# A change to a kernel

A Trainium2 kernel in raw Bass. Each change is traced through the code before it is run; then its result is given, and at the end why.

## The inputs

From the reference program:

~~~python
kernel_name = 'mk_vit_tower_cls_d2_tok_img768_r4_91ecee'
~~~

The reference program's inputs, by name, type and shape:

~~~text
x: float32 [32, 3, 64, 64]
cls_tok: float32 [1, 1, 192]
L0_tok_W: float32 [192, 768]
L0_attn_e: float32 [2, 512, 192]
L0_attn_p: float32 [2, 512, 192]
L0_attn_ln_w: float32 [192]
L0_attn_W_qk: float32 [12, 192]
L0_attn_W_o: float32 [192, 2304]
L0_attn_wte: float32 [50257, 192]
L0_ffn_attn_q: float32 [4, 192, 768]
L0_ffn_attn_k: float32 [4, 192, 768]
L0_ffn_attn_v: float32 [4, 192, 768]
L0_ffn_attn_o: float32 [4, 768, 192]
L0_ffn_ffn_wi: float32 [4, 192, 768]
L0_ffn_ffn_wo: float32 [4, 768, 192]
L0_ffn_ln1: float32 [4, 192]
L0_ffn_ln2: float32 [4, 192]
L0_ffn_ln_f: float32 [192]
L0_ffn_rel_emb: float32 [32, 12]
L0_ffn_gate_w: float32 [2, 192, 8]
L0_ffn_moe_w1: float32 [2, 8, 192, 768]
L0_ffn_moe_w2: float32 [2, 8, 768, 192]
L1_attn_A_real: float32 [64]
L1_attn_A_imag: float32 [64]
L1_attn_B: float32 [64, 192]
L1_attn_C: float32 [192, 64]
L1_ffn_wr: float32 [16, 192]
L1_ffn_w1: float32 [16, 768, 192]
L1_ffn_b1: float32 [16, 768]
L1_ffn_w2: float32 [16, 192, 768]
L1_ffn_b2: float32 [16, 192]
~~~

## The kernel

This version passes the check below. Parts that the changes do not touch are left out, as marked.

~~~python
from contextlib import ExitStack
import numpy as np
import concourse.bass as bass
from concourse import mybir
F32 = mybir.dt.float32
U32 = mybir.dt.uint32
ALU = mybir.AluOpType
ACT = mybir.ActivationFunctionType
AX = mybir.AxisListType
BATCH, SEQ, D = 32, 17, 192
TOK = BATCH * SEQ
IMGS = 7
TT = IMGS * SEQ
NT = 5
TPAD = NT * TT
LAST = TOK - (NT - 1) * TT
KD = D // 2
CH = TOK // 2
H = 12
DK = 64
HD = H * DK
FF = 768
FT = FF // 128
E0, E1 = 8, 16
LAYERS = 4
NPIX = 768
VOCAB = 50257
WROWS = 14
WCH = VOCAB // 128 // WROWS
WTAIL = VOCAB - WCH * WROWS * 128
WBUF = 4
W_PE = range(5, 8)
W_DVE = [j for j in range(WCH) if j not in W_PE]
NEG = -1.0e30
DT = 0.01
NSTATE = 64
def rows(g):
    return TT if g < NT - 1 else LAST
class Chain:
    def __init__(self, eng, sem):
        self.eng, self.sem, self.base, self.n = eng, sem, 0, 0
    def link(self, ins):
        self.n += 1
        ins.then_inc(self.sem, 1)
        self.eng.wait_ge(self.sem, self.base + self.n)
def build(nc, xst, w_tok, k2, cls, wte_main, wte_tail, ln_w, wqk, wot, causal, nreg, clsmask,
# ... lines 47 to 49 left out
    with ctx:
        def sb(name, shape, dt=F32):
            return ctx.enter_context(nc.sbuf_tensor(name, shape, dt))
        def sem(name):
            return ctx.enter_context(nc.semaphore(name))
        ps = ctx.enter_context(nc.psum_tensor("ps", [128, 8, 512], F32))
        res = sb("res", [TT, NT, D])
        hid = sb("hid", [TT, NT, D])
        xs = sb("xs", [TT, NT, D])
        xT = sb("xT", [KD, 2, TPAD])
        idn = sb("idn", [128, 128])
        mask_sb = sb("mask_sb", [TT, TT])
        biasM = sb("biasM", [TT, 12, TT])
        lnw_sb = sb("lnw_sb", [KD, 2, 1])
        ln1_sb = sb("ln1_sb", [KD, 2, LAYERS])
        ln2_sb = sb("ln2_sb", [KD, 2, LAYERS])
        lnc = [sb(f"lnc{i}", [KD, 2, 1]) for i in range(2)]
        idle = sb("idle", [TT, 1])
        stats = sb("stats", [TT, NT, 6])
        mv = sb("mv", [TT, NT, 2])
        rstd = sb("rstd", [TT, NT])
        mhalf = sb("mhalf", [TT, NT])
        prob = [sb(f"prob{i}", [TT, 12, TT]) for i in range(2)]
# ... lines 73 to 79 left out
        def w_part(i, *shape):
            n = shape[1] * shape[2]
            return wreg[0:shape[0], i:i + n].rearrange("p (a b) -> p a b", a=shape[1]), i + n
# ... lines 83 to 148 left out
        s_wot = sem("wot_in")
        wte_used = sem("wte_summed_dve")
        wte_used_pe = sem("wte_summed_pe")
        pe_sum_out = sem("pe_sum_out")
        zeroed = sem("zeroed")
        xp_ready = sem("xp_ready")
        fold_ready = sem("fold_ready")
        fold_out = sem("fold_out")
        tok_ready = sem("tok_ready")
        tok_out = sem("tok_out")
        n_stats = sem("norm_stats")
        n_rstd = sem("norm_rstd")
        n_scaled = sem("norm_scaled")
        n_T = sem("norm_transposed")
        n_outA = sem("norm_out_act")
        n_outD = sem("norm_out_dve")
        qs_ready = sem("qs_ready")
        a_s = sem("a_scores")
        a_masked = sem("a_masked")
        a_exp = sem("a_exp")
# ... lines 169 to 176 left out
        r_out = sem("rel_out")
# ... lines 178 to 203 left out
        o_ready = sem("o_ready")
        o_out = sem("o_out")
# ... lines 206 to 208 left out
        y_out = sem("y_out")
# ... lines 210 to 223 left out
        p_chain = sem("pool_chain")
        fin = sem("fin")
        s_out = sem("out_stored")
        N_CONST = 15
        SCALE = 1.0 / float(np.sqrt(np.float32(D)))
        NORM_L = 3
        NORM_F = NORM_L + 2 * LAYERS
        def pos(h):
            return 6 * (h % 2) + h // 2
        block = ctx.enter_context(nc.Block())
        @block.sync
        def _(sp):
            sp.dma_start(wtok_sb[:, :, :], w_tok).then_inc(s_in, 16)
# ... lines 237 to 245 left out
            for dst, src in small:
                sp.dma_start(dst, src).then_inc(s_const, 16)
            for j in range(WCH):
                if j == 2:
                    sp.dma_start(wot_sb, wot).then_inc(s_wot, 16)
                if j >= WBUF:
                    if j - WBUF in W_PE:
# ... lines 253 to 256 left out
                if j == 6:
                    for dst, src in ((lnf_sb[:, :], ln_f.to_broadcast([TT, D])),
                                     (wr_sb[:, :, :], wr), (b2_sb[:, :], b2), (bt_sb[:, :, :], bt),
                                     (ct_sb[:, :], ct)):
                        sp.dma_start(dst, src).then_inc(s_cn2, 16)
            sp.wait_ge(zeroed, 2)
            sp.dma_start(part[0:WTAIL, len(W_DVE), :], wte_tail).then_inc(s_wtail, 16)
            sp.wait_ge(rbc_ready, 1)
            for L in range(LAYERS):
                lp, odd = divmod(L, 2)
                def load(dst, src, arrived, used, count):
                    if L:
                        sp.wait_ge(used, count)
                    sp.dma_start(dst, src[L]).then_inc(arrived, 16)
                load(wq_sb[:, :, :], wq, w_in["wq"], qk_ready, 12 * L)
                load(wk_sb[:, :, :], wk, w_in["wk"], qk_ready, 12 * L)
# ... lines 273 to 277 left out
                if odd:
# ... lines 279 to 281 left out
                    with sp.Fori(0, E0 // 2) as ep:
                        for u in range(2):
                            e = E0 * lp + 2 * ep + u
                            sp.wait_ge(up_ready[u], FT * (5 * lp + 1 + ep))
                            sp.dma_start(ew1_sb[u], ew1[bass.ds(e, 1)].rearrange("a p k f -> (a p) k f")).then_inc(e1_in[u], 16)
                            sp.wait_ge(down_ready[u], NT * (5 * lp + 1 + ep))
                            sp.dma_start(ew2_sb[u], ew2[bass.ds(e, 1)].rearrange("a p k f -> (a p) k f")).then_inc(e2_in[u], 16)
            with sp.Fori(0, E1 // 2) as ep:
                for u in range(2):
                    e = 2 * E0 + 2 * ep + u
                    sp.wait_ge(up_ready[u], FT * (5 * LAYERS // 2 + ep))
                    sp.dma_start(ew1_sb[u], ew1[bass.ds(e, 1)].rearrange("a p k f -> (a p) k f")).then_inc(e1_in[u], 16)
                    sp.wait_ge(down_ready[u], NT * (5 * LAYERS // 2 + ep))
                    sp.dma_start(eb1_sb[u][:, :], eb1[bass.ds(2 * ep + u, 1)].rearrange("a p f -> (a p) f")).then_inc(eb_in[u], 16)
                    sp.dma_start(ew2_sb[u], ew2[bass.ds(e, 1)].rearrange("a p k f -> (a p) k f")).then_inc(e2_in[u], 16)
            sp.wait_ge(fin, 1)
            for g in range(NT):
# ... lines 299 to 301 left out
        def _(pool):
            link = Chain(pool, p_chain)
            def norm_rstd(n):
                pool.wait_ge(n_stats, n + 1)
                nc.gpsimd.tensor_tensor(rstd[:, :], rstd[:, :], mhalf[:, :], ALU.pow).then_inc(n_rstd, 1)
            nc.gpsimd.memset(xp[:, :, :], 0.0).then_inc(zeroed, 1)
            nc.gpsimd.memset(part[:, len(W_DVE), :], 0.0).then_inc(zeroed, 1)
            nc.gpsimd.memset(mhalf[:, :], -0.5).then_inc(zeroed, 1)
            nc.gpsimd.memset(onesv[:, :], 1.0 / VOCAB).then_inc(zeroed, 1)
            nc.gpsimd.memset(ones[:, :], 1.0).then_inc(zeroed, 1)
            pool.wait_ge(s_in, 48)
            pool.wait_ge(zeroed, 5)
            for m in range(6):
                nc.gpsimd.tensor_copy(
# ... lines 316 to 318 left out
            norm_rstd(1)
            pool.wait_ge(s_const, 16 * N_CONST)
            pool.wait_ge(xp_ready, 6)
            for g in range(NT):
                if g == 0:
                    pool.wait_ge(n_outA, NT)
                    pool.wait_ge(n_outD, NT)
                if g == 1:
                    pool.wait_ge(r_ready, 1)
                if g >= 2:
                    pool.wait_ge(a_s, g - 1)
                for k in range(2):
                    nc.gpsimd.tensor_tensor(
                        qs[g % 2][:, k, :, :],
                        xT[:, k, g * TT:(g + 1) * TT].unsqueeze(1).to_broadcast([KD, H, TT]),
                        wqk_sb[:, k, :].unsqueeze(2).to_broadcast([KD, H, TT]), ALU.mult).then_inc(qs_ready, 1)
            pool.wait_ge(r_out, 1)
            for h in range(H):
                last = nc.gpsimd.tensor_tensor(
# ... lines 338 to 340 left out
                last.then_inc(biasm_ready, 1)
            pool.wait_ge(biasm_ready, H)
            pool.wait_ge(a_s, NT)
            for n, room in enumerate((kT[0][64:128, :, :], kT[1][0:64, :, :], qT[:, :, TOK:TPAD],
                                      kT[0][0:64, :, TOK:TPAD], kT[1][64:128, :, TOK:TPAD])):
                nc.gpsimd.memset(room, 0.0).then_inc(zero_kv, 1)
                pool.wait_ge(zero_kv, n + 1)
            norm_rstd(2)
            with pool.Fori(0, LAYERS) as L:
                norm_rstd(NORM_L + 2 * L)
                norm_rstd(NORM_L + 1 + 2 * L)
            for n in range(NORM_F, NORM_F + 3):
                norm_rstd(n)
        @block.scalar
        def _(act):
            def norm_out(v, col=None):
                for g in range(NT):
                    act.wait_ge(n_T, NT * v + g + 1)
                    src = ps[0:KD, 4 + g % 2, 0:TT]
                    dst = xT[:, 0, g * TT:(g + 1) * TT]
                    if col is None:
                        nc.scalar.activation(dst, src, ACT.Copy).then_inc(n_outA, 1)
                    else:
                        nc.scalar.activation(dst, src, ACT.Copy, scale=col[:, 0, :]).then_inc(n_outA, 1)
            def exps(i, scale):
                for h in range(H):
                    last = nc.scalar.activation(prob[i][:, pos(h), :], prob[i][:, pos(h), :], ACT.Exp,
                                                bias=nmx[i][:, h:h + 1], scale=scale,
                                                accum_out=rsum[i][:, h:h + 1])
                return last
            for f in range(6):
                act.wait_ge(fold_ready, f + 1)
                nc.scalar.activation(wfold[:, f, :], ps[:, f % 4, 0:D],
                                     ACT.Copy).then_inc(fold_out, 1)
            act.wait_ge(wte_used_pe, len(W_PE))
            nc.scalar.activation(pe_sum[:, :], ps[0:1, 0, 0:2 * D], ACT.Copy).then_inc(pe_sum_out, 1)
            act.wait_ge(s_const, 16 * N_CONST)
            norm_out(0, lnw_sb)
            for g in range(NT):
                act.wait_ge(a_masked, g + 1)
                exps(g % 2, SCALE).then_inc(a_exp, 1)
                for b in range(6):
                    act.wait_ge(a_p, 6 * g + b + 1)
                    nc.scalar.activation(po_sb[:, 2 * b:2 * b + 2, :].rearrange("p h d -> p (h d)"),
                                         ps[0:TT, 6 + b % 2, 0:2 * D], ACT.Copy).then_inc(a_pout, 1)
                for r in range(3):
                    act.wait_ge(a_T, 3 * g + r + 1)
                    nc.scalar.activation(probT[:, 4 * r:4 * r + 4, :].rearrange("p h t -> p (h t)"),
                                         ps[0:TT, 4 + r % 2, 0:4 * TT], ACT.Copy).then_inc(a_Tout, 1)
            act.wait_ge(avg_T, 1)
            nc.scalar.activation(avgB[:, :, :], ps[0:KD, 4, 0:2 * TT].rearrange("p (k t) -> p k t", k=2),
                                 ACT.Copy).then_inc(avg_out, 1)
            def hidden_out(j, u, func, bias=None):
                for f in range(FT):
                    act.wait_ge(up_ready[u], FT * j + f + 1)
                    b = 0.0 if bias is None else bias[:, f:f + 1]
                    nc.scalar.activation(hidden[u][:, f, :].rearrange("p (c n) -> p c n", c=2),
                                         ps[:, 2 * (f % 2):2 * (f % 2) + 2, 0:CH], func, bias=b).then_inc(hid_out, 1)
            act.wait_ge(zero_kv, 5)
            with act.Fori(0, LAYERS // 2) as lp:
                for odd in range(2):
                    L = 2 * lp + odd
                    norm_out(1 + 2 * L, lnc[0])
                    for m in range(6):
                        act.wait_ge(qk_ready, 12 * L + 2 * m + 1)
                        nc.scalar.activation(qT[:, m, 0:TOK].rearrange("p (c n) -> p c n", c=2),
                                             ps[:, 0:2, 0:CH], ACT.Copy).then_inc(q_out, 1)
                    for g in range(0, NT, 2):
                        act.wait_ge(v_ready, NT * L + g + 1)
                        nc.scalar.activation(v_sb[:, g, :].rearrange("p (c n) -> p c n", c=2),
                                             ps[0:TT, 4:6, 0:HD // 2], ACT.Copy).then_inc(v_outA, 1)
                    for g in range(-2, NT):
                        if g >= 0:
                            act.wait_ge(ctx_ready, NT * L + g + 1)
                            if g >= 1:
                                act.wait_ge(o_ready, NT * L + g)
                            nc.scalar.activation(
                                ctxT[:, :, :].rearrange("p m t -> p (m t)")[:, 0:4 * TT], ps[:, 6, 0:4 * TT],
                                ACT.Copy)
                            nc.scalar.activation(
                                ctxT[:, :, :].rearrange("p m t -> p (m t)")[:, 4 * TT:], ps[:, 7, 0:2 * TT],
                                ACT.Copy).then_inc(ctx_out, 1)
                        if g + 2 < NT:
                            act.wait_ge(s_max, NT * L + g + 3)
                            exps(g % 2, 1.0).then_inc(e_ready, 1)
                    norm_out(2 + 2 * L, lnc[1])
                    if odd:
                        act.wait_ge(g_mx, lp + 1)
                        nc.scalar.activation(gsm[:, 1, :], gsm[:, 0, :], ACT.Exp).then_inc(g_exp, 1)
                    hidden_out(5 * lp, odd, ACT.Relu)
                with act.Fori(0, E0 // 2) as ep:
                    for u in range(2):
                        hidden_out(5 * lp + 1 + ep, u, ACT.Gelu)
            norm_out(1 + 2 * LAYERS)
            norm_out(2 + 2 * LAYERS)
            act.wait_ge(g_mx, LAYERS // 2 + 1)
            for g in range(NT):
                nc.scalar.activation(cw[:, g, :], logit[:, g, :], ACT.Exp, bias=gsm[:, 0, g:g + 1],
                                     accum_out=gsm[:, 1, g:g + 1]).then_inc(g_exp, 1)
            act.wait_ge(cwT_ready, NT)
            nc.scalar.activation(cwT[:, 0:4 * TT], ps[0:E1, 2, 0:4 * TT], ACT.Copy).then_inc(cwT_out, 1)
            nc.scalar.activation(cwT[:, 4 * TT:], ps[0:E1, 3, 0:TT], ACT.Copy).then_inc(cwT_out, 1)
            with act.Fori(0, E1 // 2) as ep:
                for u in range(2):
                    act.wait_ge(eb_in[u], 16 * (ep + 1))
                    hidden_out(5 * LAYERS // 2 + ep, u, ACT.Gelu, eb1_sb[u])
        @block.vector
        def _(dve):
            chain = Chain(dve, d_chain)
            link = chain.link
            V = nc.vector
            def layer_norm(n, src, dst, eps, signal):
                for g in range(NT):
                    last = V.bn_stats(stats[:, g, :], src[:, g, :])
# ... lines 455 to 457 left out
                link(last)
                V.tensor_scalar(rstd[:, :], mv[:, :, 1], eps, None, ALU.add).then_inc(n_stats, 1)
                dve.wait_ge(n_rstd, n + 1)
                for g in range(NT):
                    ins = V.tensor_scalar(dst[:, g, :], src[:, g, :], mv[:, g, 0:1], rstd[:, g:g + 1],
                                          ALU.subtract, ALU.mult)
                    if signal:
                        ins.then_inc(n_scaled, 1)
                    elif g == NT - 1:
                        link(ins)
            def t5_norm(n, src, dst, signal):
                for g in range(NT):
                    last = V.tensor_tensor_reduce(out=dst[:, g, :], in0=src[:, g, :], in1=src[:, g, :], scale=1.0 / D,
                                                  scalar=0.0, op0=ALU.mult, op1=ALU.add, accum_out=mv[:, g, 1:2])
                link(last)
                V.tensor_scalar(rstd[:, :], mv[:, :, 1], 1e-6, None, ALU.add).then_inc(n_stats, 1)
                dve.wait_ge(n_rstd, n + 1)
                for g in range(NT):
                    ins = V.tensor_scalar(dst[:, g, :], src[:, g, :], rstd[:, g:g + 1], None, ALU.mult)
                    if signal:
                        ins.then_inc(n_scaled, 1)
                    elif g == NT - 1:
                        link(ins)
            def norm_out(v, col=None):
                for g in range(NT):
                    dve.wait_ge(n_T, NT * v + g + 1)
                    src = ps[0:KD, 6 + g % 2, 0:TT]
                    dst = xT[:, 1, g * TT:(g + 1) * TT]
                    if col is None:
                        V.tensor_copy(dst, src).then_inc(n_outD, 1)
                    else:
                        V.tensor_scalar(dst, src, col[:, 1, :], None, ALU.mult).then_inc(n_outD, 1)
            dve.wait_ge(s_const, 16 * N_CONST)
            c = lambda i: lam[:, i:i + 1]
# ... lines 492 to 510 left out
            def sum_wte(j):
                dve.wait_ge(s_wte[j % WBUF], 16 * (j // WBUF + 1))
                V.tensor_reduce(part[:, W_DVE.index(j), :], wte_sb[:, j % WBUF, :, :].rearrange("p r d -> p d r"),
                                AX.X, ALU.add).then_inc(wte_used, 1)
            for j in W_DVE[:5]:
                sum_wte(j)
            for g in range(NT):
                dve.wait_ge(tok_ready, g + 1)
                V.scalar_tensor_tensor(
                    out=res[:, g, :], in0=cls_sb[:, :], scalar=cmask_sb[:, 0:1],
                    in1=ps[0:TT, 4 + g % 4, 0:D], op0=ALU.mult, op1=ALU.add).then_inc(tok_out, 1)
            dve.wait_ge(tok_out, NT)
            layer_norm(0, res, xs, 1e-5, False)
            layer_norm(1, xs, xs, 1e-5, True)
            norm_out(0, lnw_sb)
            dve.wait_ge(r_ready, 1)
            V.tensor_copy(R_sb[:, :, :].rearrange("p t h -> p (t h)"), ps[0:TT, 7, 0:SEQ * H]).then_inc(r_out, 1)
            def masked_max0(g):
                i = g % 2
                dve.wait_ge(a_s, g + 1)
                if g >= 2:
                    dve.wait_ge(a_T, 3 * (g - 1))
                link(V.tensor_tensor(
                    prob[i][:, :, :].rearrange("p (c h) t -> p c h t", c=4),
                    ps[0:TT, 0:4, 0:3 * TT].rearrange("p c (h t) -> p c h t", h=3),
                    mask_sb[:, :].unsqueeze(1).unsqueeze(1).to_broadcast([TT, 4, 3, TT]), ALU.add))
                link(V.tensor_reduce(mx[i][:, :].rearrange("p (h c) -> p c h", c=2),
                                     prob[i][:, :, :].rearrange("p (c h) t -> p c h t", c=2), AX.X, ALU.max))
                V.tensor_scalar(nmx[i][:, :], mx[i][:, :], -SCALE, None, ALU.mult).then_inc(a_masked, 1)
            later = iter(W_DVE[5:])
            masked_max0(0)
            for g in range(NT):
                i = g % 2
                sum_wte(next(later))
                dve.wait_ge(a_exp, g + 1)
                link(V.reciprocal(rinv[:, :], rsum[i][:, :]))
                link(V.tensor_scalar(rinv[:, :], rinv[:, :], nreg_sb[:, 0:1], None, ALU.mult))
# ... lines 548 to 555 left out
                dve.wait_ge(a_y, g + 1)
                V.tensor_tensor(res[:, g, :], res[:, g, :], ps[0:TT, 5, 0:D], ALU.add).then_inc(a_yout, 1)
            for j in later:
                sum_wte(j)
            dve.wait_ge(wte_used, len(W_DVE))
            dve.wait_ge(s_wtail, 16)
            link(V.tensor_reduce(psum_all[:, :], part[:, :, :].rearrange("p j d -> p d j"), AX.X, ALU.add))
            dve.wait_ge(pe_sum_out, 1)
            link(V.tensor_tensor(psum_all[0:1, :], psum_all[0:1, :], pe_sum[:, 0:D], ALU.add))
            V.tensor_tensor(psum_all[0:1, :], psum_all[0:1, :], pe_sum[:, D:2 * D], ALU.add).then_inc(avg_sum, 1)
            dve.wait_ge(rbc_ready, 1)
            dve.wait_ge(a_yout, NT)
# ... lines 568 to 574 left out
            def gate_weights(v, width):
                for g in range(NT):
                    link(V.tensor_scalar(cwb[:, 0:width], iota_sb[:, 0:width], idf[:, g, 0:1], gsm[:, 2, g:g + 1],
                                         ALU.is_equal, ALU.mult))
                    link(V.tensor_scalar(cw[:, g, 0:width], iota_sb[:, 0:width], idf[:, g, 1:2], gsm[:, 3, g:g + 1],
                                         ALU.is_equal, ALU.mult))
                    ins = V.tensor_tensor(cw[:, g, 0:width], cw[:, g, 0:width], cwb[:, 0:width], ALU.add)
                    if g == NT - 1:
                        ins.then_inc(cw_ready, 1)
                        dve.wait_ge(cw_ready, v + 1)
                    else:
                        link(ins)
            def top2(src, width):
                V.memset(idle[:, :], 0.0)
                for g in range(NT):
                    last = V.max(top[:, g, :], src[:, g, 0:width])
                link(last)
                V.memset(idle[:, :], 0.0)
                for g in range(NT):
                    last = V.max_index(idx[:, g, :], top[:, g, :], src[:, g, 0:width])
                link(last)
                link(V.tensor_copy(idf[:, :, :], idx[:, :, 0:2]))
            def layer(lp, odd, base, per):
                L = 2 * lp + odd
                chain.base, chain.n = base, 0
                for w, src in enumerate((ln1_sb, ln2_sb)):
                    last = V.tensor_copy(lnc[w][:, :, :], src[:, :, bass.ds(L, 1)])
                link(last)
                t5_norm(NORM_L + 2 * L, hid, xs, True)
                norm_out(1 + 2 * L, lnc[0])
                for m in range(6):
                    dve.wait_ge(qk_ready, 12 * L + 2 * m + 2)
                    V.tensor_copy(kT[0][0:64, m, 0:TOK].rearrange("p (c n) -> p c n", c=2), ps[0:64, 2:4, 0:CH])
                    V.tensor_copy(kT[1][64:128, m, 0:TOK].rearrange("p (c n) -> p c n", c=2),
                                  ps[64:128, 2:4, 0:CH]).then_inc(k_out, 1)
                for g in range(1, NT, 2):
# ... lines 611 to 613 left out
                def masked_max(g):
                    i = g % 2
                    dve.wait_ge(s_ready, NT * L + g + 1)
                    ins = V.tensor_tensor(
                        prob[i][:, :, :].rearrange("p (c h) t -> p c (h t)", c=4), ps[0:TT, 0:4, 0:3 * TT],
                        biasM[:, :, :].rearrange("p (c h) t -> p c (h t)", c=4), ALU.add)
                    ins.then_inc(s_masked, 1)
                    dve.wait_ge(s_masked, NT * L + g + 1)
                    link(V.tensor_reduce(mx[i][:, :].rearrange("p (h c) -> p c h", c=2),
                                         prob[i][:, :, :].rearrange("p (c h) t -> p c h t", c=2), AX.X, ALU.max))
                    V.tensor_scalar(nmx[i][:, :], mx[i][:, :], -1.0, None, ALU.mult).then_inc(s_max, 1)
                def add_o(g):
                    dve.wait_ge(o_ready, NT * L + g + 1)
                    V.tensor_tensor(hid[:, g, :], hid[:, g, :], ps[0:TT, 7, 0:D], ALU.add).then_inc(o_out, 1)
                def normalise(g):
                    i = g % 2
                    dve.wait_ge(e_ready, NT * L + g + 1)
                    link(V.reciprocal(rinv[:, :], rsum[i][:, :]))
                    V.tensor_tensor(prob[i][:, :, :].rearrange("p (c h) t -> p c h t", c=2),
                                    prob[i][:, :, :].rearrange("p (c h) t -> p c h t", c=2),
                                    rinv[:, :].rearrange("p (h c) -> p c h", c=2).unsqueeze(3).to_broadcast([TT, 2, 6, TT]),
                                    ALU.mult).then_inc(p_ready, 1)
                masked_max(0)
                masked_max(1)
                normalise(0)
                for g in range(NT):
                    for r in range(3):
                        if r == 2 and g >= 1:
                            add_o(g - 1)
                        dve.wait_ge(at_ready, 3 * (NT * L + g) + r + 1)
                        V.tensor_copy(probT[:, 4 * r:4 * r + 4, :].rearrange("p h t -> p (h t)"),
                                      ps[0:TT, 4 + (15 * odd + 3 * g + r) % 2, 0:4 * TT]).then_inc(at_out, 1)
                    if g + 1 < NT:
                        normalise(g + 1)
                    if g + 2 < NT:
                        masked_max(g + 2)
                add_o(NT - 1)
                dve.wait_ge(o_out, NT * (L + 1))
                t5_norm(NORM_L + 1 + 2 * L, hid, xs, True)
                norm_out(2 + 2 * L, lnc[1])
                if odd:
                    dve.wait_ge(lg_ready, lp + 1)
                    V.tensor_copy(logit[:, :, 0:E0], ps[0:TT, 7, 0:NT * E0].rearrange(
                        "p (g e) -> p g e", g=NT)).then_inc(lg_out, 1)
                    dve.wait_ge(lg_out, lp + 1)
                    top2(logit, E0)
                    V.tensor_tensor(gsm[:, 0, :], top[:, :, 1], top[:, :, 0], ALU.subtract).then_inc(g_mx, 1)
                    dve.wait_ge(g_exp, lp + 1)
                    link(V.tensor_scalar(gsm[:, 4, :], gsm[:, 1, :], 1.0, None, ALU.add))
                    link(V.reciprocal(gsm[:, 2, :], gsm[:, 4, :]))
                    link(V.tensor_tensor(gsm[:, 3, :], gsm[:, 1, :], gsm[:, 2, :], ALU.mult))
                    gate_weights(lp, E0)
                add_ffn(10 * lp + odd, 5 * lp, odd)
                assert chain.n == per, (odd, chain.n)
            def add_ffn(t, j, u):
                for g in range(NT):
                    dve.wait_ge(down_ready[u], NT * j + g + 1)
                    r = rows(g)
                    V.tensor_tensor(hid[0:r, g, :], hid[0:r, g, :],
                                    ps[0:r, 4 + g % 4, 0:D], ALU.add).then_inc(y_out, 1)
                dve.wait_ge(y_out, NT * (t + 1))
                V.memset(idle[:, :], 0.0)
            def add_expert(t, j, u, e, dst):
                dve.wait_ge(y_out, NT * t)
                for g in range(NT):
                    dve.wait_ge(down_ready[u], NT * j + g + 1)
                    r = rows(g)
                    V.scalar_tensor_tensor(out=dst[0:r, g, :],
                                           in0=ps[0:r, 4 + g % 4, 0:D],
                                           scalar=cw[0:r, g, bass.ds(e, 1)], in1=dst[0:r, g, :],
                                           op0=ALU.mult, op1=ALU.add).then_inc(y_out, 1)
            base = chain.n
            PER = [2 + NT + NT + 1, 2 + NT + NT + 1 + 3 + 3 + 3 * NT - 1]
            with dve.Fori(0, LAYERS // 2) as lp:
                for odd in range(2):
                    layer(lp, odd, base + (PER[0] + PER[1]) * lp + PER[0] * odd, PER[odd])
                with dve.Fori(0, E0 // 2) as ep:
                    for u in range(2):
                        add_expert(10 * lp + 2 + 2 * ep + u, 5 * lp + 1 + ep, u, 2 * ep + u, hid)
            chain.base, chain.n = 0, base + (PER[0] + PER[1]) * (LAYERS // 2)
            dve.wait_ge(y_out, NT * 20)
            t5_norm(NORM_F, hid, xs, False)
            dve.wait_ge(s_cn2, 16 * 5)
# ... lines 697 to 718 left out
            for g in range(NT):
                dve.wait_ge(ss_y, g + 1)
                r = rows(g)
                V.tensor_tensor(res[0:r, g, :], res[0:r, g, :],
                                ps[0:r, 4 + g % 4, 0:D], ALU.add).then_inc(ss_yout, 1)
            dve.wait_ge(ss_yout, NT)
            layer_norm(NORM_F + 2, res, xs, 1e-5, True)
            norm_out(2 + 2 * LAYERS)
            dve.wait_ge(n_scaled, NT * (3 + 2 * LAYERS))
            for g in range(NT):
                last = V.tensor_tensor(res[:, g, :], res[:, g, :], xs[:, g, :], ALU.add)
            link(last)
            dve.wait_ge(lg_ready, LAYERS // 2 + 1)
            link(V.tensor_copy(logit[:, :, :], ps[0:TT, 0, 0:NT * E1].rearrange("p (g e) -> p g e", g=NT)))
            link(V.tensor_reduce(gsm[:, 5, :], logit[:, :, :], AX.X, ALU.max))
            V.tensor_scalar(gsm[:, 0, :], gsm[:, 5, :], -1.0, None, ALU.mult).then_inc(g_mx, 1)
            dve.wait_ge(g_exp, LAYERS // 2 + NT)
            link(V.reciprocal(gsm[:, 4, :], gsm[:, 1, :]))
            link(V.tensor_tensor(logit[:, :, :], cw[:, :, :],
# ... lines 738 to 743 left out
            for g in range(NT):
                dve.wait_ge(b2_ready, g + 1)
                r = rows(g)
                V.tensor_tensor(res[0:r, g, :], res[0:r, g, :], ps[0:r, 4 + g % 4, 0:D], ALU.add).then_inc(b2_out, 1)
            dve.wait_ge(b2_out, NT)
            with dve.Fori(0, E1 // 2) as ep:
                for u in range(2):
                    add_expert(20 + 2 * ep + u, 5 * LAYERS // 2 + ep, u, 2 * ep + u, res)
            dve.wait_ge(y_out, NT * 36)
            V.tensor_copy(lam[:, 14:15], lam[:, 13:14]).then_inc(fin, 1)
        @block.tensor
        def _(pe):
            T = nc.tensor
            def slot(g, n=TT):
                return ps[0:n, 4 + g % 4, 0:D]
            def tile(g, r=TT):
                return slice(g * TT, g * TT + r)
            def norm_transposes(v):
                for g in range(NT):
                    pe.wait_ge(n_scaled, NT * v + g + 1)
                    if g >= 2:
                        pe.wait_ge(n_outA, NT * v + g - 1)
                        pe.wait_ge(n_outD, NT * v + g - 1)
                    for k in range(2):
                        last = T.transpose(ps[0:KD, 4 + 2 * k + g % 2, 0:TT],
                                           xs[:, g, k * KD:(k + 1) * KD], idn[0:TT, 0:TT])
                    last.then_inc(n_T, 1)
            def normed(v):
                pe.wait_ge(n_outA, NT * (v + 1))
                pe.wait_ge(n_outD, NT * (v + 1))
            pe.wait_ge(s_in, 48)
# ... lines 775 to 793 left out
                for row in range(0, WROWS, 2):
                    last = T.matmul(ps[:, 0, 0:2 * D], ones[:, :],
                                    wte_sb[:, j % WBUF, row:row + 2, :].rearrange("p r d -> p (r d)"),
                                    start=(j == W_PE[0] and row == 0), stop=(j == W_PE[-1] and row == WROWS - 2))
                last.then_inc(wte_used_pe, 1)
            pe.wait_ge(s_const, 16 * N_CONST)
            norm_transposes(0)
            normed(0)
            for t in range(SEQ):
                last = T.matmul(ps[0:TT, 7, t * H:(t + 1) * H], oh_sb[:, t, :], rel_sb[:, :], start=True, stop=True)
            last.then_inc(r_ready, 1)
            def scores(g):
                pe.wait_ge(qs_ready, 2 * (g + 1))
                if g >= 1:
                    pe.wait_ge(a_masked, g)
                for h in range(H):
                    p = pos(h)
                    for k in range(2):
                        last = T.matmul(ps[0:TT, p // 3, (p % 3) * TT:(p % 3 + 1) * TT], qs[g % 2][:, k, h, :],
                                        qs[g % 2][:, k, h, :], start=(k == 0), stop=(k == 1))
                last.then_inc(a_s, 1)
            pe.wait_ge(pe_sum_out, 1)
            scores(0)
            pe.wait_ge(s_wot, 16)
            pe.wait_ge(r_out, 1)
            for g in range(NT):
                for b in range(6):
                    n = 6 * g + b
                    if n >= 2:
                        pe.wait_ge(a_pout, n - 1)
                    for k in range(2):
                        last = T.matmul(ps[0:TT, 6 + b % 2, 0:2 * D], xT[:, k, tile(g)],
                                        wot_sb[:, k, 2 * b:2 * b + 2, :].rearrange("p h d -> p (h d)"),
                                        start=(k == 0), stop=(k == 1))
                    last.then_inc(a_p, 1)
                if g + 1 < NT:
                    scores(g + 1)
                pe.wait_ge(a_norm, g + 1)
                for r in range(3):
                    if r == 1 and g >= 1:
                        pe.wait_ge(a_yout, g)
                    if r == 2:
# ... lines 836 to 839 left out
                    last.then_inc(a_T, 1)
                pe.wait_ge(a_Tout, 3 * (g + 1))
                pe.wait_ge(a_pout, 6 * (g + 1))
                for h in range(H):
                    last = T.matmul(ps[0:TT, 5, 0:D], probT[:, pos(h), :], po_sb[:, h, :], start=(h == 0), stop=(h == H - 1))
                last.then_inc(a_y, 1)
            pe.wait_ge(avg_sum, 1)
            for k in range(2):
                last = T.matmul(ps[0:KD, 4, k * TT:(k + 1) * TT], psum_all[:, k * KD:(k + 1) * KD], onesv[:, :],
                                start=True, stop=True)
            last.then_inc(avg_T, 1)
            pe.wait_ge(avg_out, 1)
            for h in range(H):
# ... lines 853 to 857 left out
            def up(t, u, w1):
                for f in range(FT):
                    if f >= 2:
                        pe.wait_ge(hid_out, FT * t + f - 1)
                    for c in range(2):
                        for k in range(2):
                            last = T.matmul(ps[:, 2 * (f % 2) + c, 0:CH], w1[:, k, f * 128:(f + 1) * 128],
                                            xT[:, k, c * CH:(c + 1) * CH], start=(k == 0), stop=(k == 1))
                    last.then_inc(up_ready[u], 1)
            def down(t, u, w2, first=False):
                if not first:
                    pe.wait_ge(y_out, NT * t)
                for g in range(NT):
                    if g == NT - 1:
                        pe.wait_ge(y_out, NT * t + 1)
                    for f in range(FT):
                        if g == 0:
                            pe.wait_ge(hid_out, FT * t + f + 1)
                        last = T.matmul(slot(g, rows(g)), hidden[u][:, f, tile(g, rows(g))], w2[:, f, :],
                                        start=(f == 0), stop=(f == FT - 1))
                    last.then_inc(down_ready[u], 1)
            with pe.Fori(0, LAYERS // 2) as lp:
                for odd in range(2):
                    L = 2 * lp + odd
# ... lines 882 to 907 left out
                    def scores2(g):
                        if g == 0:
                            pe.wait_ge(q_out, 6 * (L + 1))
                            pe.wait_ge(k_out, 6 * (L + 1))
                        else:
                            pe.wait_ge(s_masked, NT * L + g)
                        for h in range(H):
                            p = pos(h)
                            last = T.matmul(ps[0:TT, p // 3, (p % 3) * TT:(p % 3 + 1) * TT], qT[:, h // 2, tile(g)],
                                            kT[h % 2][:, h // 2, tile(g)], start=True, stop=True)
                        last.then_inc(s_ready, 1)
                    def project(g):
                        if g == 0:
                            pe.wait_ge(w_in["wo"], 16 * (L + 1))
                        pe.wait_ge(ctx_out, NT * L + g + 1)
                        if g >= 1:
                            pe.wait_ge(o_out, NT * L + g)
                        for m in range(6):
                            last = T.matmul(ps[0:TT, 7, 0:D], ctxT[:, m, :], wo_sb[:, m, :],
                                            start=(m == 0), stop=(m == 5))
                        last.then_inc(o_ready, 1)
# ... lines 929 to 1011 left out
def tables():
# ... lines 1013 to 1029 left out
    iota = np.tile(np.arange(E1, dtype=np.float32), (TT, 1))
    return dict(k2=k2.reshape(2, 128, 256).transpose(1, 0, 2), causal=causal, nreg=nreg, clsmask=clsmask,
                onehot=onehot, block_mask=block, ident=np.eye(128, dtype=np.float32), iota=iota)
def kernel(x, cls_tok, L0_tok_W, L0_attn_e, L0_attn_p, L0_attn_ln_w, L0_attn_W_qk, L0_attn_W_o, L0_attn_wte,
# ... lines 1034 to 1041 left out
    def halves(w):
        w = a(w)
        w = w.reshape(w.shape[:-2] + (2, KD, w.shape[-1]))
        return w.swapaxes(-3, -2)
    def sixths(w):
        w = a(w)
        w = w.reshape(w.shape[:-2] + (6, 128, w.shape[-1]))
        return w.swapaxes(-3, -2)
# ... lines 1050 to 1079 left out
    for name, v in ins.items():
        v = _np.ascontiguousarray(v)
        arrays[f"in_{name}"] = v
        args[name] = nc.dram_tensor(f"in_{name}", v.shape, _mybir.dt.from_np(v.dtype), kind="ExternalInput").ap()
    out = nc.dram_tensor("out", [TOK, D], _mybir.dt.float32, kind="ExternalOutput").ap()
# ... lines 1085 to 1088 left out
~~~

## The check

Each version is built for the chip and then run in the instruction-level simulator with its race detector on. The run must end, and the outputs must be finite and agree with the reference within bounds. A version can fail by a data race, a semaphore race, a deadlock, NaN or inf, wrong values, a read of memory that it has not written, or a refusal by the build. The simulator fills memory that was never written with NaN and refuses most reads of bytes that still belong to an earlier tile. The race detector takes semaphore waits and drains, with what follows from them, as order. Queue order serves between TensorE's matmuls and transposes, except in the row-tile case below; on another engine it does not order a compute instruction's write after an earlier compute instruction's read, whatever the distance. It also counts as data races, when nothing orders them, two engines on one PSUM bank and 32-partition quadrant, reads included; two matmuls from different row tiles of one tiling mode into one bank and quadrant; and two Pool instructions in which different Q7 cores both read or both write the same 16 partitions, the cores being counted from each operand's start partition. A wait on an engine's compute instruction covers its earlier compute instructions. Most reads of SBUF or PSUM bytes last written under another tensor's name are refused, padding included.

## Change 1, to the kernel above

~~~diff
--- before.py
+++ after.py
@@ -158,6 +158,8 @@
         tok_out = sem("tok_out")
         n_stats = sem("norm_stats")
         n_rstd = sem("norm_rstd")
+        t_stats = sem("tile_norm_stats")
+        t_rstd = sem("tile_norm_rstd")
         n_scaled = sem("norm_scaled")
         n_T = sem("norm_transposed")
         n_outA = sem("norm_out_act")
@@ -227,7 +229,7 @@
         N_CONST = 15
         SCALE = 1.0 / float(np.sqrt(np.float32(D)))
         NORM_L = 3
-        NORM_F = NORM_L + 2 * LAYERS
+        NORM_F = NORM_L + LAYERS // 2
         def pos(h):
             return 6 * (h % 2) + h // 2
         block = ctx.enter_context(nc.Block())
@@ -346,9 +348,13 @@
                 nc.gpsimd.memset(room, 0.0).then_inc(zero_kv, 1)
                 pool.wait_ge(zero_kv, n + 1)
             norm_rstd(2)
-            with pool.Fori(0, LAYERS) as L:
-                norm_rstd(NORM_L + 2 * L)
-                norm_rstd(NORM_L + 1 + 2 * L)
+            with pool.Fori(0, LAYERS // 2) as lp:
+                norm_rstd(NORM_L + lp)
+                for q in range(3):
+                    for g in range(NT):
+                        pool.wait_ge(t_stats, NT * (3 * lp + q) + g + 1)
+                        nc.gpsimd.tensor_tensor(rstd[:, g:g + 1], rstd[:, g:g + 1], mhalf[:, g:g + 1],
+                                                ALU.pow).then_inc(t_rstd, 1)
             for n in range(NORM_F, NORM_F + 3):
                 norm_rstd(n)
         @block.scalar
@@ -376,17 +382,23 @@
             nc.scalar.activation(pe_sum[:, :], ps[0:1, 0, 0:2 * D], ACT.Copy).then_inc(pe_sum_out, 1)
             act.wait_ge(s_const, 16 * N_CONST)
             norm_out(0, lnw_sb)
-            for g in range(NT):
-                act.wait_ge(a_masked, g + 1)
-                exps(g % 2, SCALE).then_inc(a_exp, 1)
+            def project0_out(g):
                 for b in range(6):
                     act.wait_ge(a_p, 6 * g + b + 1)
                     nc.scalar.activation(po_sb[:, 2 * b:2 * b + 2, :].rearrange("p h d -> p (h d)"),
                                          ps[0:TT, 6 + b % 2, 0:2 * D], ACT.Copy).then_inc(a_pout, 1)
+            project0_out(0)
+            act.wait_ge(a_masked, 1)
+            exps(0, SCALE).then_inc(a_exp, 1)
+            for g in range(NT):
                 for r in range(3):
                     act.wait_ge(a_T, 3 * g + r + 1)
                     nc.scalar.activation(probT[:, 4 * r:4 * r + 4, :].rearrange("p h t -> p (h t)"),
                                          ps[0:TT, 4 + r % 2, 0:4 * TT], ACT.Copy).then_inc(a_Tout, 1)
+                if g + 1 < NT:
+                    act.wait_ge(a_masked, g + 2)
+                    exps((g + 1) % 2, SCALE).then_inc(a_exp, 1)
+                    project0_out(g + 1)
             act.wait_ge(avg_T, 1)
             nc.scalar.activation(avgB[:, :, :], ps[0:KD, 4, 0:2 * TT].rearrange("p (k t) -> p k t", k=2),
                                  ACT.Copy).then_inc(avg_out, 1)
@@ -465,12 +477,18 @@
                         ins.then_inc(n_scaled, 1)
                     elif g == NT - 1:
                         link(ins)
+            def mean_square(src, dst, g):
+                return V.tensor_tensor_reduce(out=dst[:, g, :], in0=src[:, g, :], in1=src[:, g, :], scale=1.0 / D,
+                                              scalar=1e-6, op0=ALU.mult, op1=ALU.add, accum_out=rstd[:, g:g + 1])
+            def tile_stats(g):
+                mean_square(hid, xs, g).then_inc(t_stats, 1)
+            def tile_scale(q, g):
+                dve.wait_ge(t_rstd, NT * q + g + 1)
+                V.tensor_scalar(xs[:, g, :], hid[:, g, :], rstd[:, g:g + 1], None, ALU.mult).then_inc(n_scaled, 1)
             def t5_norm(n, src, dst, signal):
                 for g in range(NT):
-                    last = V.tensor_tensor_reduce(out=dst[:, g, :], in0=src[:, g, :], in1=src[:, g, :], scale=1.0 / D,
-                                                  scalar=0.0, op0=ALU.mult, op1=ALU.add, accum_out=mv[:, g, 1:2])
-                link(last)
-                V.tensor_scalar(rstd[:, :], mv[:, :, 1], 1e-6, None, ALU.add).then_inc(n_stats, 1)
+                    last = mean_square(src, dst, g)
+                last.then_inc(n_stats, 1)
                 dve.wait_ge(n_rstd, n + 1)
                 for g in range(NT):
                     ins = V.tensor_scalar(dst[:, g, :], src[:, g, :], rstd[:, g:g + 1], None, ALU.mult)
@@ -600,7 +618,8 @@
                 for w, src in enumerate((ln1_sb, ln2_sb)):
                     last = V.tensor_copy(lnc[w][:, :, :], src[:, :, bass.ds(L, 1)])
                 link(last)
-                t5_norm(NORM_L + 2 * L, hid, xs, True)
+                if not odd:
+                    t5_norm(NORM_L + lp, hid, xs, True)
                 norm_out(1 + 2 * L, lnc[0])
                 for m in range(6):
                     dve.wait_ge(qk_ready, 12 * L + 2 * m + 2)
@@ -625,6 +644,7 @@
                 def add_o(g):
                     dve.wait_ge(o_ready, NT * L + g + 1)
                     V.tensor_tensor(hid[:, g, :], hid[:, g, :], ps[0:TT, 7, 0:D], ALU.add).then_inc(o_out, 1)
+                    dve.wait_ge(o_out, NT * L + g + 1)
                 def normalise(g):
                     i = g % 2
                     dve.wait_ge(e_ready, NT * L + g + 1)
@@ -640,16 +660,19 @@
                     for r in range(3):
                         if r == 2 and g >= 1:
                             add_o(g - 1)
+                            tile_stats(g - 1)
                         dve.wait_ge(at_ready, 3 * (NT * L + g) + r + 1)
                         V.tensor_copy(probT[:, 4 * r:4 * r + 4, :].rearrange("p h t -> p (h t)"),
                                       ps[0:TT, 4 + (15 * odd + 3 * g + r) % 2, 0:4 * TT]).then_inc(at_out, 1)
+                    if g >= 1:
+                        tile_scale(3 * lp + 2 * odd, g - 1)
                     if g + 1 < NT:
                         normalise(g + 1)
                     if g + 2 < NT:
                         masked_max(g + 2)
                 add_o(NT - 1)
-                dve.wait_ge(o_out, NT * (L + 1))
-                t5_norm(NORM_L + 1 + 2 * L, hid, xs, True)
+                tile_stats(NT - 1)
+                tile_scale(3 * lp + 2 * odd, NT - 1)
                 norm_out(2 + 2 * L, lnc[1])
                 if odd:
                     dve.wait_ge(lg_ready, lp + 1)
@@ -663,15 +686,20 @@
                     link(V.reciprocal(gsm[:, 2, :], gsm[:, 4, :]))
                     link(V.tensor_tensor(gsm[:, 3, :], gsm[:, 1, :], gsm[:, 2, :], ALU.mult))
                     gate_weights(lp, E0)
-                add_ffn(10 * lp + odd, 5 * lp, odd)
+                add_ffn(10 * lp + odd, 5 * lp, odd, 3 * lp + 1)
                 assert chain.n == per, (odd, chain.n)
-            def add_ffn(t, j, u):
+            def add_ffn(t, j, u, q):
                 for g in range(NT):
                     dve.wait_ge(down_ready[u], NT * j + g + 1)
                     r = rows(g)
-                    V.tensor_tensor(hid[0:r, g, :], hid[0:r, g, :],
-                                    ps[0:r, 4 + g % 4, 0:D], ALU.add).then_inc(y_out, 1)
-                dve.wait_ge(y_out, NT * (t + 1))
+                    V.tensor_tensor(hid[0:r, g, :], hid[0:r, g, :], ps[0:r, 4 + g % 4, 0:D], ALU.add).then_inc(y_out, 1)
+                    if u == 0:
+                        dve.wait_ge(y_out, NT * t + g + 1)
+                        tile_stats(g)
+                        if g >= 1:
+                            tile_scale(q, g - 1)
+                if u == 0:
+                    tile_scale(q, NT - 1)
                 V.memset(idle[:, :], 0.0)
             def add_expert(t, j, u, e, dst):
                 dve.wait_ge(y_out, NT * t)
@@ -683,7 +711,7 @@
                                            scalar=cw[0:r, g, bass.ds(e, 1)], in1=dst[0:r, g, :],
                                            op0=ALU.mult, op1=ALU.add).then_inc(y_out, 1)
             base = chain.n
-            PER = [2 + NT + NT + 1, 2 + NT + NT + 1 + 3 + 3 + 3 * NT - 1]
+            PER = [1 + NT + NT, 1 + NT + NT + 3 + 3 + 3 * NT - 1]
             with dve.Fori(0, LAYERS // 2) as lp:
                 for odd in range(2):
                     layer(lp, odd, base + (PER[0] + PER[1]) * lp + PER[0] * odd, PER[odd])
@@ -812,11 +840,7 @@
                         last = T.matmul(ps[0:TT, p // 3, (p % 3) * TT:(p % 3 + 1) * TT], qs[g % 2][:, k, h, :],
                                         qs[g % 2][:, k, h, :], start=(k == 0), stop=(k == 1))
                 last.then_inc(a_s, 1)
-            pe.wait_ge(pe_sum_out, 1)
-            scores(0)
-            pe.wait_ge(s_wot, 16)
-            pe.wait_ge(r_out, 1)
-            for g in range(NT):
+            def project0(g):
                 for b in range(6):
                     n = 6 * g + b
                     if n >= 2:
@@ -826,6 +850,12 @@
                                         wot_sb[:, k, 2 * b:2 * b + 2, :].rearrange("p h d -> p (h d)"),
                                         start=(k == 0), stop=(k == 1))
                     last.then_inc(a_p, 1)
+            pe.wait_ge(s_wot, 16)
+            pe.wait_ge(r_out, 1)
+            project0(0)
+            pe.wait_ge(pe_sum_out, 1)
+            scores(0)
+            for g in range(NT):
                 if g + 1 < NT:
                     scores(g + 1)
                 pe.wait_ge(a_norm, g + 1)
@@ -843,6 +873,8 @@
                 for h in range(H):
                     last = T.matmul(ps[0:TT, 5, 0:D], probT[:, pos(h), :], po_sb[:, h, :], start=(h == 0), stop=(h == H - 1))
                 last.then_inc(a_y, 1)
+                if g + 1 < NT:
+                    project0(g + 1)
             pe.wait_ge(avg_sum, 1)
             for k in range(2):
                 last = T.matmul(ps[0:KD, 4, k * TT:(k + 1) * TT], psum_all[:, k * KD:(k + 1) * KD], onesv[:, :],
~~~

### Trace

1. The hunks in order.
- Semaphores `t_stats` and `t_rstd` are added.
- `NORM_F` goes from 3+8=11 to 3+2=5.
- Pool loop: 2 trips, each one `norm_rstd(NORM_L + lp)` and 15 per-tile pows on `rstd[:, g:g+1]`.
- ACT: `project0_out(0)` moves ahead of the first exps; later order is a_T copies, exps g+1, project0_out(g+1).
- DVE: `mean_square` accumulates into `rstd` with scalar=1e-6; `tile_stats`, `tile_scale` are added; `t5_norm` is rewritten.
- `layer`: t5_norm only when even; per-tile norm in the attention loop and in `add_ffn` for u == 0; `PER` shrinks.
- PE: `project0(0)` runs before `scores(0)`, and `project0(g+1)` after the a_y matmuls.

2. Norm counts. n_stats users: layer_norm 0 and 1, an unseen one at n=2, then NORM_L+lp for lp=0,1 (3,4), then NORM_F=5, and 6, 7 later. Pool runs norm_rstd(1), (2), 3, 4, then range(5,8). DVE uses `t5_norm(NORM_F, ...)` and `layer_norm(NORM_F + 2, ...)` = 7. The counts are consecutive. The n+1 in the wait inside Fori is affine in lp, as before.

3. Per-tile counts. Per lp, DVE calls tile_stats: even attention 5 (q=3lp), add_ffn u=0 5 (q=3lp+1), odd attention 5 (q=3lp+2*odd=3lp+2). Pool waits `NT*(3*lp+q)+g+1`. These match: 15 per trip, 30 in all. Odd's add_ffn does nothing, and the next even layer starts with t5_norm. For odd layers, norm 1+2L is supplied by the even add_ffn. n_scaled: per lp, t5 5 + 5 + 5 + 5 = 20 = two norms for each of two layers, so PE's `NT*v+g+1` values are unchanged.

4. Deadlock between DVE and PE in add_ffn: PE `down` waits y_out NT*t (previous) if not `first`, and NT*t+1 at g=4, which DVE gives after down_ready g=0. DVE waits t_rstd after tile_stats, and Pool only needs t_stats. No cycle. Pool order: after norm_rstd(3) the 15 per-tile pows, then norm_rstd(4). DVE's order is the same.

5. RAW inside the tile path. Does tile_stats(g) read hid[:, g] after its write? add_o now waits o_out NT*L+g+1; add_ffn waits `NT*t+g+1` with t=10*lp. y_out per lp: 5*(2+8)=50, agreeing with 10*lp. Closed.

6. Does tile_scale(g) write xs[:, g] after tile_stats wrote xs[:, g] as scratch? It waits t_rstd, which Pool increments after waiting t_stats of that tile. Ordered. WAR of tile_stats writing xs[:, g] against PE transposes of the previous norm: in even attention, tile_stats(0) follows norm_out of the previous norm, whose n_T waits cover PE reads of every tile. In add_ffn, norm_out(2+2L) waited all n_T. In odd attention, norm_out(1+2L) likewise. Closed by `dve.wait_ge(n_T, NT * v + g + 1)`.

7. rstd hazards. tile_stats(g) writes column g. Earlier DVE reads of rstd column g by the previous norm's tile_scale: the detector gives no order from queue for write after read on DVE. From t5_norm scaling (inc n_scaled), PE waits it, n_T follows, and DVE waits n_T: ordered. The tile_scale reads also increment n_scaled and the chain n_scaled → n_T → DVE holds. t5_norm at lp=1 writes rstd after odd attention's tile_scale: norm_out closed it. NORM_F: last tile_scale at lp=1 odd, likewise closed. Pool's pow on column g+1 versus DVE's read of column g: distinct bytes. Pool's write ordered against the next DVE write by t_rstd waits.

8. norm_rstd at Pool: pow over the whole rstd. For t5_norm, `last.then_inc(n_stats, 1)` is the fifth mean_square; a wait on it covers the earlier ones on DVE. Column writes done. Closed. Old `link(last)` also ordered the scaled dst write after scratch write: now n_rstd does it.

9. hid reads and writes. First t5_norm in lp=1 reads hid after add_expert; is the wait there? add_expert's last y_out increments were not waited by it; the old layer relied on chain links: `link(last)` on lnc copies, a wait on a later DVE instruction covers its earlier ones. Still present and precedes the if. For odd, hid was read by tile_scale(q, g) in add_ffn and is then written by add_o in the odd layer: norm_out waits chain through n_scaled. In attention, tile_scale(g-1) reads hid[:, g-1], next written in add_ffn after norm_out. Good. Odd layer add_ffn writes hid without per-tile waits; then `add_expert` waits `y_out NT*t`, t=10lp+2: matches. The `y_out` for add_ffn u=1: the removed `dve.wait_ge(y_out, NT*(t+1))` is followed by a memset only and then add_expert's own wait.

10. lnc: written at each layer's start; readers were ACT and DVE norm_out of the previous layer. `lnc[0]` in the odd layer: DVE writes lnc after even's norm_outs. ACT's read of lnc[1] in norm_out(2+2L) even must precede: DVE has waited down_ready, which needs hid_out, which ACT issues after norm_out. Ordered, and unchanged. DVE's own read precedes through n_outD → PE up → down_ready. In odd, RAW: link(last), then norm_out reads. Fine.

11. PER: t5_norm lost its link in each of 2 uses. Count even: 1 (lnc) + NT masked_max links + NT normalise links = 11, equal to 1+NT+NT. Odd adds top2: 3 links, then 3 gsm, then gate_weights 3*5-1=14. Matches; tile functions use none. After the loop, base formula uses PER, and t5_norm(NORM_F, signal False) links its last scale; Chain counts self-adjust.

12. Does the tile path deadlock in attention? At g, r==2, DVE does add_o(g-1), tile_stats, then the r=2 copy, then tile_scale(g-1) waiting Pool. Pool waits only t_stats. Pool's zero_kv work precedes. No cycle.

13. PE reads of n_scaled: now odd layer's transposes may start early. norm_transposes(1+2L) sits in an unseen span after down on the PE queue in program order. The transposes write banks 4–7 (`4 + 2*k + g % 2`), the same as `slot(g)`. Does PE wait DVE's y_out reads of slots? n_scaled for tile g comes after add of tile g but, with the delayed scale, tile_scale(0) comes after add of g=1. Transposes g=0 write banks 4 and 6. Bank 4 holds slots g=0 and g=4; bank 6 slot g=2. With the old code, all n_scaled came after y_out full. Now n_scaled for tile 0 is signalled after adds 0 and 1 only, while DVE's add of tile 2 reads bank 6 and add of tile 4 reads bank 4. PE, having finished down, needs n_scaled NT*v+1 only unless an unseen line waits y_out. For v=1+2L with L odd, printed `norm_transposes` waits just n_scaled and, for g>=2, n_outA/n_outD. Unprinted lines 882 to 907 hold the call; a y_out wait could stand there.

14. The same check for attention: norm 2+2L transposes write banks 4 to 7; ctx, at and o banks too. PE issues them after project(4), and bank 7 is read by add_o(4). Transposes g=0 write 4 and 6; g=1 writes 5 and 7. n_scaled for g=1 comes from tile_scale(1), which DVE issues at attention g=2, ahead of add_o(4). Transpose tile 1, k=1 goes to bank 7 while add_o(4) reads `ps[0:TT, 7, 0:D]`, and it overwrites that projection. g=1 has no n_outA wait, only `n_scaled NT*v+2`, already satisfied. Formerly n_scaled followed `dve.wait_ge(o_out, NT*(L+1))`. Whether the unseen 929 to 1011 waits o_out is not printed; the old version did not need it, as n_scaled implied it, and the diff adds none.

15. Could it be that bank 7 is protected by program order? PE project(4) writes bank 7, then transposes 0 and 1 follow at once; DVE must wait o_ready, then read. Nothing printed orders the transpose after that read. The unseen lines would need an o_out wait for NT*(L+1).

16. ACT/PE stage 0: project0(0) uses banks 6,7; R in bank 7 guarded by `r_out`. xT is normed. project0(g+1) writes banks 6,7 after a_y; po_sb overwritten by project0_out(g+1) while a_y matmuls read it: a_p(g+1) increment comes after them on PE, closed. scores(0) banks 0–3 after pe_sum_out; ACT gives pe_sum_out before. probT unaffected. prob[i] exps for g+1 need a_masked g+2, given by DVE; DVE masks g+1 in its unseen lines, not needing project0.

17. Forecast: stage 0 closes, counts close; the early n_scaled leaves bank 7 against add_o(4) and banks 4 and 6 against the add_ffn reads ordered only if unseen waits stand there. The likely first failure is a PSUM data race in layer 0's second norm.

Verdict before the run: it fails with a data race (chance of passing: 30 in 100).

### Result

The version failed with a data race.

~~~text
PsumBankConflict: PSUM bank conflict (core 0): DVE READ(ps) and the earlier PE WRITE(ps) both use PSUM bank 7, partitions 0-31, and nothing orders them: the earlier instruction is PE instruction #708 and engine DVE is only synchronized with PE instructions through #704.
Prior Instruction I-3706 :  PE Matmult out=[dt.float32@ps_set+3584:[[4096, 96], [1, 119]]] in=[dt.float32@idn_set:[[128, 119], [1, 119]], dt.float32@xs_set+288:[[960, 119], [1, 96]]] start_tensor_calc=True stop_tensor_calc=True is_transpose=True tile_size=(128, 128) tile_position=(0, 0)  update:S[norm_transposed]++1
Current Instruction I-1724 : DVE TensorTensor wait:S[o_ready]>=R[DVE_tmp_1663] out=[dt.float32@hid_set+768:[[960, 119], [1, 192]]] in=[dt.float32@hid_set+768:[[960, 119], [1, 192]], dt.float32@ps_set+3584:[[4096, 119], [1, 192]]] op=AluOpType.add  update:S[o_out]++1
~~~

## Trying a fix

Steps 14 and 15 found it: PE #708 is tile 1's second transpose (`xs_set+288`), released by early `n_scaled`, against `add_o(4)` reading bank 7. Step 13's reads of banks 4 and 6 share the slip. Each needs the last addition before the transposes.

~~~diff
--- before.py
+++ after.py
@@ -697,8 +697,7 @@
                         dve.wait_ge(y_out, NT * t + g + 1)
                         tile_stats(g)
-                        if g >= 1:
-                            tile_scale(q, g - 1)
                 if u == 0:
-                    tile_scale(q, NT - 1)
+                    for g in range(NT):
+                        tile_scale(q, g)
                 V.memset(idle[:, :], 0.0)
             def add_expert(t, j, u, e, dst):
@@ -959,4 +958,6 @@
                                             start=(m == 0), stop=(m == 5))
                         last.then_inc(o_ready, 1)
+                        if g == NT - 1:
+                            pe.wait_ge(o_out, NT * L + NT)
                     scores2(0)
                     scores2(1)
~~~

PE now waits for all five `o_out` increments before leaving `project(4)`; `add_o(4)` needs only work ahead of that wait, so no cycle arises. In `add_ffn` the statistics stay per tile, but every `n_scaled` follows the fifth addition, which frees banks 4 to 7. Semaphore totals and `PER` are unchanged. The remaining risk is a fault in later stages that the first race hid, or in the left-out PE order. Chance of passing: 85 in 100.

The patched version failed with a data race.

~~~text
RaceCondition: Single-core race (core 0)
WRITE(lnc0) without proper synchronization with prior op READ(lnc0) which is Activation instruction #214, but this WRITE is only synchronized with Activation instructions through #213.
Prior Instruction I-860 : ACT Activation wait:S[norm_transposed]>=R[Activation_tmp_857] out=[dt.float32@xT_set:[[1190, 96], [1, 119]]] in=[dt.float32@ps_set+2048:[[4096, 96], [1, 119]], 0, dt.float32@lnc0_set:[[2, 96], [1, 1]], 0] func=ActivationFunctionType.Copy  update:S[norm_out_act]++1
Current Instruction I-1828 : DVE TensorCopy out=[dt.float32@lnc0_set:[[2, 96], [1, 2]]] in=[dt.float32@ln1_sb_set:R[DVE_tmp_1833][[8, 96], [4, 2]]] 
~~~

### A second try, on top of the first

The bank 7 conflict is gone; a second fault that it hid now shows. Counting ACT activations gives 118 through `avgB`, then 95 in layer 0, so #214 is tile 0 of the odd layer's `norm_out(1 + 2 * L, lnc[0])`. Its input comes from a transpose released by `tile_scale` in the even `add_ffn`. DVE writes the odd layer's `lnc` only afterwards, at the start of `layer`. ACT can therefore read the previous layer's weights, and the write races with that read, which step 10 missed. Formerly the odd layer's own `t5_norm` gave `n_scaled` after the copies. This repair copies both weights before those signals, yet after the even layer's readers: the `down_ready` waits cover `lnc[1]` too. Between the additions and the scales both hold. The odd layer then loses one link in `PER`.

~~~diff
--- before.py
+++ after.py
@@ -616,8 +616,8 @@
                 L = 2 * lp + odd
                 chain.base, chain.n = base, 0
-                for w, src in enumerate((ln1_sb, ln2_sb)):
-                    last = V.tensor_copy(lnc[w][:, :, :], src[:, :, bass.ds(L, 1)])
-                link(last)
                 if not odd:
+                    for w, src in enumerate((ln1_sb, ln2_sb)):
+                        last = V.tensor_copy(lnc[w][:, :, :], src[:, :, bass.ds(L, 1)])
+                    link(last)
                     t5_norm(NORM_L + lp, hid, xs, True)
                 norm_out(1 + 2 * L, lnc[0])
@@ -687,7 +687,7 @@
                     link(V.tensor_tensor(gsm[:, 3, :], gsm[:, 1, :], gsm[:, 2, :], ALU.mult))
                     gate_weights(lp, E0)
-                add_ffn(10 * lp + odd, 5 * lp, odd, 3 * lp + 1)
+                add_ffn(10 * lp + odd, 5 * lp, odd, 3 * lp + 1, L)
                 assert chain.n == per, (odd, chain.n)
-            def add_ffn(t, j, u, q):
+            def add_ffn(t, j, u, q, L):
                 for g in range(NT):
                     dve.wait_ge(down_ready[u], NT * j + g + 1)
@@ -698,4 +698,6 @@
                         tile_stats(g)
                 if u == 0:
+                    for w, src in enumerate((ln1_sb, ln2_sb)):
+                        V.tensor_copy(lnc[w][:, :, :], src[:, :, bass.ds(L + 1, 1)])
                     for g in range(NT):
                         tile_scale(q, g)
@@ -711,5 +713,5 @@
                                            op0=ALU.mult, op1=ALU.add).then_inc(y_out, 1)
             base = chain.n
-            PER = [1 + NT + NT, 1 + NT + NT + 3 + 3 + 3 * NT - 1]
+            PER = [1 + NT + NT, NT + NT + 3 + 3 + 3 * NT - 1]
             with dve.Fori(0, LAYERS // 2) as lp:
                 for odd in range(2):
~~~

Each odd `norm_out` now reads `lnc` through `n_scaled` and `n_T`, which cover the copies ahead of the scales; the even readers precede `down_ready`. The even layer still has 11 links and the odd one now 30, matching `PER`. Risks are the removed odd link having ordered something else, and a later fault still hidden; the waits on `n_T` and the attention links make the first unlikely. Chance of passing: 84 in 100.

The patched version passed the check.

The run confirms that the wait in `project`, the scales moved behind the additions in the even `add_ffn`, the earlier `lnc` copies and the smaller `PER` pass together; the patched version was not run on a chip. Both faults are cured. Given up is the overlap of `tile_scale` with the even `add_ffn` additions. The wait in `project` also holds back tile 0, whose transposes avoid bank 7. A `y_out` wait after the even `down` would likely have kept the `add_ffn` overlap; the call lies in left-out lines.

## Why change 1 failed

Before the change, `dve.wait_ge(o_out, NT * (L + 1))` stood ahead of every `n_scaled` of the second norm and so protected bank 7. Likewise the `lnc` copies stood ahead of the odd layer's own `t5_norm`, so that its `n_scaled` signals carried them through PE and `n_T` to ACT.

The first rule comes from the message and from the Trainium skill's PSUM page: two engines on one bank and quadrant at the same time raise `PSUM_COLLISION`. If the two accesses overlapped on a chip, the run would complete with that error and the read could return wrong data; the transpose could also overwrite the projection before it is added.

The second rule comes from the second message: an operand that one engine writes and another reads needs a chain of waits between the two accesses. The message reports the write as unordered after the read; here the read needs the new weights, so the chain has to run from the write to the read. A chained link on DVE does not by itself order a read on ACT, and a signal covers only the instructions ahead of it.

The trace in hindsight. Step 14 decided it, naming the tile 1, k=1 transpose against `add_o(4)` in bank 7. The first result settles its doubt about unprinted lines for that pair. Step 13's `add_ffn` pairs in banks 4 and 6 were never reported; the patched version puts all additions of the even `add_ffn` ahead of its scales, and that hunk was not run alone.

Step 10 is false: "In odd, RAW: link(last), then norm_out reads. Fine." That link orders DVE only. ACT's `norm_out(1 + 2 * L, lnc[0])` waits only for `n_T`, which early `n_scaled` from the even `add_ffn` can release before the odd layer's copies into `lnc[0]`. The first try's run showed this second race, and the patched version makes those copies before the scales.

To carry over. When a norm's single late signal is split into per-tile early signals, list everything the old signal implied on each engine: the last reads of the PSUM banks that the consumer writes next, and the small operands that another engine reads after it.
